# A change to a kernel

A Trainium2 kernel in raw Bass. Each change is traced through the code before it is run; then its result is given, and at the end why.

## The inputs

From the reference program:

~~~python
kernel_name = 'mk_decoder_postln_d1_seqx_r8_9e42a9'
~~~

The reference program's inputs, by name, type and shape:

~~~text
x: float32 [8, 128, 512]
ctx_4096: float32 [8, 128, 512]
L0_attn_scales_q: float32 [4, 4096]
L0_attn_scales_k: float32 [4, 1024]
L0_attn_scales_v: float32 [4, 1024]
L0_attn_scales_o: float32 [32, 512]
L0_attn_qw_q: int32 [512, 4096]
L0_attn_qw_k: int32 [512, 1024]
L0_attn_qw_v: int32 [512, 1024]
L0_attn_qw_o: int32 [4096, 512]
L0_xattn_Wq: float32 [512, 512]
L0_xattn_bq: float32 [512]
L0_xattn_Wk: float32 [512, 512]
L0_xattn_bk: float32 [512]
L0_xattn_Wv: float32 [512, 512]
L0_xattn_bv: float32 [512]
L0_ffn_weight: float32 [512, 512]
L0_ffn_lora_A: float32 [8, 512, 16]
L0_ffn_lora_B: float32 [8, 16, 512]
L0_ffn_gw1: float32 [32, 512]
L0_ffn_gb1: float32 [32]
L0_ffn_ln_gamma: float32 [32]
L0_ffn_ln_beta: float32 [32]
L0_ffn_gw2: float32 [8, 32]
L0_ffn_gb2: float32 [8]
~~~

## The kernel

This version passes the check below. Parts that the changes do not touch are left out, as marked.

~~~python
from contextlib import ExitStack
import numpy as np
import concourse.bass as bass
from concourse import mybir
F32 = mybir.dt.float32
F32R = mybir.dt.float32r
BF16 = mybir.dt.bfloat16
I32 = mybir.dt.int32
U32 = mybir.dt.uint32
ALU = mybir.AluOpType
ACT = mybir.ActivationFunctionType
AX = mybir.AxisListType
P = 128
NB = 8
T = NB * P
D = 512
KC = D // P
NKV = 8
QPK = 4
NT = 2 + QPK
HALF = T // 2
LOW = P // 2
SC = 2 * (P + LOW)
BPH = NB // 2
ZERO = 8.0
SCALE = 1.0 / float(np.sqrt(P))
NEG = -3.0e38
XH = 16
XD = D // XH
XSCALE = 1.0 / float(np.sqrt(XD))
E = 8
R = 16
ER = E * R
GH = 4 * E
CAPACITY = float(int(3.0 * T / E))
ALPHA = 1.0 / R
EPS = 1e-5
# ... lines 38 to 44 stand in the diff
POOL_WEIGHTS = [0, 1, 2]
ACT_WEIGHTS = [3, 4, 5]
ARENA = 32768
HEADS_AT = 20480
OUTS = QPK * KC
RING = 3
LAST = 2 * NKV - 1
PRODUCTS = (
    "G0 G1 G2 G3 G4 G5 G6 G7 G8 O0 G9 O1 G10 G11 G12 G13 O2 O3 G14 G15 G16 O4 O5 G17 O6 G18 G19 O7 G20 O8 G21 "
    "O9 G22 G23 O10 O11 O12 O13 O14 O15").split()
FIRST_TILES = [0, 2, 3, 4, 5, 1]
FIRST_SUMS = "0.1 0.2 2.1 0.3 2.2 3.1 2.3 3.2 4.1 3.3 4.2 5.1 4.3 5.2 1.1 5.3 1.2 1.3".split()
TURNS = "V T0 T1 W0 T2 T3 W1".split()
def wait(eng, sem, value):
    if isinstance(value, int) and value <= 0:
        return
    eng.wait_ge(sem, value)
def build(nc, t, out):
    with ExitStack() as ctx:
        def sb(name, shape, dt=F32):
            return ctx.enter_context(nc.sbuf_tensor(name, shape, dt))
        def sem(name):
            return ctx.enter_context(nc.semaphore(name))
        with ExitStack() as first:
            x_hi = first.enter_context(nc.sbuf_tensor("x_hi", [P, KC, T], F32R))
            x_lo = first.enter_context(nc.sbuf_tensor("x_lo", [P, KC, T], F32R))
        late = sb("late", [P, 2 * KC * T])
        with ExitStack() as first:
            w_sb = first.enter_context(nc.sbuf_tensor("w_sb", [P, NT, KC, P], F32R))
        w_area = sb("w_area", [P, NT * KC * P])
        y = sb("y", [P, NB, D])
        consts = sb("consts", [P, 2 * P + 8 * P])
        ident = consts[:, 0:P]
        ident_b = sb("ident_b", [P, P], BF16)
        mask_b = sb("mask_b", [P, 7 * LOW], BF16)
        small = sb("small", [P, 512])
        scales = sb("scales", [P, NKV * NT * KC])
        out_scales = sb("out_scales", [P, NKV * OUTS])
        wo_sb = sb("wo_sb", [P, QPK, D], F32R)
        minus_ident = sb("minus_ident", [P, P], F32R)
        with ExitStack() as first:
            first.enter_context(nc.sbuf_tensor("before_heads", [P, HEADS_AT], F32))
            heads_hi = first.enter_context(nc.sbuf_tensor("heads_hi", [P, 2, QPK, HALF], F32R))
            heads_lo = first.enter_context(nc.sbuf_tensor("heads_lo", [P, 2, QPK, HALF], F32R))
        arena = sb("arena", [P, ARENA])
        at = [0]
        def carve(*shape, base=None):
            n = int(np.prod(shape))
            if base is not None:
                at[0] = base
            a = at[0]
            at[0] += n
            assert at[0] <= ARENA, at[0]
            v = arena[:, a:a + n]
            if len(shape) == 2:
                return v.rearrange("p (a b) -> p a b", b=shape[1])
            if len(shape) == 3:
                return v.rearrange("p (a b c) -> p a b c", b=shape[1], c=shape[2])
            return v
        w_int = carve(NT * KC * P).bitcast(I32).rearrange("p (c g n) -> p c g n", c=NT, g=KC)
        wo_int = carve(QPK * D).bitcast(I32).rearrange("p (h n) -> p h n", h=QPK)
        q_t = carve(QPK, T)
        q_blocks = q_t.rearrange("p a b -> p (a b)").rearrange("p (b l h m q) -> p b l h m q", b=NB, l=2, h=2, m=2)
        k_t = carve(T)
        v_sb = carve(NB, P)
        raw = carve(RING, HALF)
        turned = carve(2, HALF)
        raw_cos = carve(2, HALF)
        probs = carve(2, 2 * SC)
        probs_t = carve(2 * SC)
        out_part = carve(2, HALF)
        assert at[0] <= HEADS_AT - KC * HALF, at[0]
        k2_halves = [carve(KC, HALF, base=HEADS_AT - KC * HALF), late[:, 3072:3072 + KC * HALF].rearrange("p (a b) -> p a b", b=HALF)]
        def scale_of(j, c, g):
            return scales[:, bass.ds((NT * KC) * j + (KC * c + g), 1)]
        def out_scale_of(j, u):
            return out_scales[:, bass.ds(OUTS * j + u, 1)]
        def y_of(half, nt):
            return y[:, half * BPH:(half + 1) * BPH, nt * P:(nt + 1) * P]
        mask = consts[:, P:2 * P]
# ... lines 125 to 134 left out
        def score_part(i):
            return slice(P * i, P * i + P) if i < 2 else slice(2 * P + LOW * (i - 2), 2 * P + LOW * (i - 1))
# ... lines 137 to 145 left out
        def low_tokens(b):
            start = P * b + LOW * (b % 2)
            return slice(start, start + LOW)
# ... lines 149 to 159 left out
        xs = carve(NB, XH * P, base=0)
# ... lines 161 to 167 left out
        x_max = late[:, 0:XH * P]
# ... lines 169 to 221 left out
        ps = ctx.enter_context(nc.psum_tensor("ps", [P, 8, 512], F32))
# ... lines 223 to 292 left out
        scored2 = sem("scored2")
        scores2_copied = sem("scores2_copied")
        scores2_copied_too = sem("scores2_copied_too")
# ... lines 296 to 329 left out
        def wait_weights(eng, j, c):
            if j == 0:
                wait(eng, w_ready, place(0, c) + 1)
            elif c in ACT_WEIGHTS:
                wait(eng, act_w_ready, len(ACT_WEIGHTS) * (j - 1) + ACT_WEIGHTS.index(c) + 1)
            else:
                wait(eng, w_ready, NT + len(POOL_WEIGHTS) * (j - 1) + POOL_WEIGHTS.index(c) + 1)
        def wait_all_weights(eng, j):
            wait(eng, w_ready, NT + len(POOL_WEIGHTS) * j)
            wait(eng, act_w_ready, len(ACT_WEIGHTS) * j)
# ... lines 340 to 343 left out
        def wait_out_read(eng, p, u):
            if out_by_act(u):
                wait(eng, out_scaled, KC * p + u // KC + 1)
            else:
                wait(eng, out_added, DVE_TILES * QPK * p + dve_index(u) + 1)
        def scaled_count(p, c, g):
            if p == 0:
                return FIRST_SUMS.index(f"{c}.{g}") + 1
            return (GROUPS - NT) * p + (KC - 1) * c + g
        def summed_count(p, c):
            return scaled_count(p, c, KC - 1)
        def place(p, c):
            return FIRST_TILES.index(c) if p == 0 else c
        def product_bank(name):
            return product_ps[PRODUCTS.index(name) % 4]
        def first_bank(u):
            return first_ps[(KC * place(0, u // KC) + u % KC) % len(first_ps)]
        def group_bank(p, u):
            if p == 0:
                return banks[first_bank(u)]
            return product_bank(f"G{u}")
        def raw_of(p, c):
            return raw_first[:, c, :] if p == 0 else raw[:, c % RING, :]
        def wait_group_read(eng, p, u):
            if u % KC == 0:
                wait(eng, act_scaled, NT * p + place(p, u // KC) + 1)
            else:
                wait(eng, dve_scaled, scaled_count(p, u // KC, u % KC))
        def out_bank(p, u):
            if p == LAST - 1:
                return banks[(1, 2, 7)[u % 3]]
            if p == LAST:
                return product_ps[u % 4]
            return product_bank(f"O{u}")
        def wait_turn_bank(f, name):
            at, body = TURNS.index(name) - 1, f
            while body >= -1:
                if at < 0:
                    at, body = at + len(TURNS), body - 1
                if TURNS[at] == "V" and -1 <= body < LAST:
                    wait(nc.tensor, v_ready, body + 2)
                    return
                if TURNS[at][0] == "W" and body >= 0:
                    wait(nc.tensor, heads_ready, BPH * body + 2 * int(TURNS[at][1:]) + 2)
                    return
                if TURNS[at][0] == "T" and body >= 0:
                    wait(nc.tensor, probs_t_ready, BPH * body + int(TURNS[at][1:]) + 1)
                    return
                at -= 1
        def wait_product_bank(f, name):
            if f == -1:
                u = int(name[1:])
                before = KC * place(0, u // KC) + u % KC - len(first_ps)
                if before >= 0:
                    wait_group_read(nc.tensor, 0, KC * FIRST_TILES[before // KC] + before % KC)
                return
            at, body = PRODUCTS.index(name) - 4, f
            while body >= 0:
                if at < 0:
                    at, body = at + len(PRODUCTS), body - 1
                    continue
                kind, u = PRODUCTS[at][0], int(PRODUCTS[at][1:])
                if kind == "G" and body < LAST:
                    wait_group_read(nc.tensor, body + 1, u)
                    return
                if kind == "O" and body >= 1:
                    wait_out_read(nc.tensor, body - 1, u)
                    return
                at -= 4
            bank = (0, 1, 2, 7)[PRODUCTS.index(name) % 4]
            places = [KC * c + g for c in FIRST_TILES for g in range(KC)]
            wait_group_read(nc.tensor, 0, [u for u in places if first_bank(u) == bank][-1])
        def att_bank(b):
            return banks[6 if b % 2 == 0 else 4]
        def x_cut_bank(g):
            return banks[6 if g % 2 == 0 else 5]
        def turn_y_bank(b):
            return banks[(1, 2, 7)[b % 3]] if b < BPH else banks[5 + b % 2]
        def turn2_bank(layer, b):
            if layer == 1:
                return banks[5]
            return banks[3 + b % 2] if b < BPH else banks[5 + b % 2]
        def proj2_bank(i):
            if i < KC:
                return banks[0]
            if i < 2 * KC:
                return banks[(3, 4, 0, 1)[i - KC]]
# ... lines 431 to 437 stand in the diff
            return RT * (p - 1) + ROPE_TILES.index(c)
        def wait_ring(eng, p, c):
            if p == 0:
                return
            if c == RING + 1:
                wait(eng, v_turned, p + 1)
            elif c >= RING:
                wait(eng, cos_done, rope_index(p, c - RING) + 1)
                wait(eng, sin_done, rope_index(p, c - RING) + 1)
            elif p > 1:
                wait(eng, cos_done, rope_index(p - 1, c + RING) + 1)
                wait(eng, sin_done, rope_index(p - 1, c + RING) + 1)
        @block.sync
        def _(sp):
            def load_x(half, g):
                sp.dma_start(x_stage[:, half, g, :],
                             t["x_t"][:, g, half * HALF:(half + 1) * HALF]).then_inc(x_in[half][g], 16)
            def load_first_w(c):
                sp.dma_start(w_int[:, c], t["qkv"][0][:, c]).then_inc(w_first_in[c], 16)
            load_x(0, 0)
            load_first_w(0)
            for g in range(1, KC):
                load_x(0, g)
            sp.dma_start(scales[:, :], t["qkv_scales"]).then_inc(scales_in, 16)
            load_first_w(2)
            load_first_w(3)
            sp.dma_start(consts[:, :], t["consts"]).then_inc(consts_in, 16)
            for c in FIRST_TILES[3:]:
                load_first_w(c)
            def load_wo_piece(j, k):
                if k == 0:
                    wait(sp, wo_ready, QPK * j)
                if k < QPK:
                    sp.dma_start(wo_int[:, k, :], t["o"][j][:, k, :]).then_inc(wo_in, 16)
            def load_w_pieces(j, tiles):
                if 0 in tiles:
                    wait_all_weights(sp, j - 1)
                for c in tiles:
                    sp.dma_start(w_int[:, c], t["qkv"][j][:, c]).then_inc(w_in, 16)
            def turn(p, c):
                wait(sp, dve_scaled, summed_count(p, c))
                i = rope_index(p, c)
                if i > 1:
                    wait(sp, rotated, RT + i - 1)
                for a, b in ((0, 64), (64, 0)):
                    sp.dma_start(turned[a:a + 64, i % 2, :], raw[b:b + 64, c % RING, :]).then_inc(turned_in[i % 2], 16)
            def turn_first(c):
                wait(sp, dve_scaled, summed_count(0, c))
                i = ROPE_TILES.index(c)
                for a, b in ((0, 64), (64, 0)):
                    sp.dma_start(turned_first[a:a + 64, i, :], raw_first[b:b + 64, c, :]).then_inc(first_turned_in[i], 16)
            turn_first(0)
            load_x(1, 0)
            load_x(1, 1)
            turn_first(2)
            load_x(1, 2)
            load_x(1, 3)
            for c in ROPE_TILES[2:]:
                turn_first(c)
            for k in range(QPK):
                load_wo_piece(0, k)
            load_w_pieces(1, range(NT))
            sp.dma_start(out_scales[:, :], t["o_scales"]).then_inc(out_scales_in, 16)
            sp.dma_start(bias_qk[:, :], t["bias_qk"]).then_inc(params_in, 16)
            sp.dma_start(gw2_t[:, :], t["gw2_t"]).then_inc(params_in, 16)
            sp.dma_start(params[:, :], t["params"].partition_broadcast(P)).then_inc(params_in, 16)
            W_PIECES = [(0, 1), (2,), (3,), (4,), (5,)]
            def first_phase(j):
                for k, c in enumerate(ROPE_TILES):
                    turn(2 * j + 1, c)
                    if j == 0 and k < BPH:
                        sp.dma_start(y[:, 2 * k:2 * k + 2, :], t["x"][:, 2 * k:2 * k + 2, :]).then_inc(y_in, 16)
                    if j in (1, 2) and k < KC:
                        half = slice((j - 1) * HALF, j * HALF)
                        sp.dma_start(ctx_t[:, k, half], t["ctx_t"][:, k, half]).then_inc(ctx_in, 16)
            def second_phase(j):
                for k, c in enumerate(ROPE_TILES):
                    turn(2 * j + 2, c)
                    load_wo_piece(j + 1, k)
                    if j + 2 < NKV:
# ... lines 518 to 539 left out
        def _(pool):
# ... lines 541 to 554 left out
            def rotate(p, c):
# ... lines 556 to 560 left out
                dst = by_block(k_t[:, half * HALF:(half + 1) * HALF]) if c == 0 else q_out(c - 2, half)
                nc.gpsimd.tensor_tensor(dst, by_block(raw_cos[:, i % 2, :]), by_block(turned[:, i % 2, :]),
                                        ALU.add).then_inc(rotated, 1)
            def add_part(p, u):
# ... lines 565 to 567 left out
                dst = y_of(p % 2, u % KC)
                nc.gpsimd.tensor_tensor(dst, by_tile(out_part[:, k % 2, :]), dst, ALU.add).then_inc(part_added, 1)
# ... lines 570 to 612 left out
            def first_cos(c):
                i = ROPE_TILES.index(c)
# ... lines 615 to 617 left out
            def first_sin(c):
                i = ROPE_TILES.index(c)
# ... lines 620 to 622 left out
            def first_total(c):
                i = ROPE_TILES.index(c)
                wait(pool, first_cos_done[i], 1)
                wait(pool, first_sin_done[i], 1)
                dst = by_block(k_t[:, 0:HALF]) if c == 0 else q_out(c - 2, 0)
                nc.gpsimd.tensor_tensor(dst, by_block(cos_first[:, i, :]), by_block(turned_first[:, i, :]),
# ... lines 629 to 647 left out
            def inverse_deviation(layer, first, count):
                nonlocal groups
                groups += 1
                pool.wait_ge(tile_stats, layer * NB + first + count)
                nc.gpsimd.tensor_scalar(var_eps[:, first:first + count], mean_var[:, first:first + count, 1], EPS, 1.0,
                                        ALU.add, ALU.mult).then_inc(eps_added, 1)
                pool.wait_ge(eps_added, groups)
                nc.gpsimd.tensor_tensor(rstd[:, first:first + count], var_eps[:, first:first + count],
                                        minus_half[:, 0:count], ALU.pow).then_inc(rstd_ready, 1)
# ... lines 657 to 662 left out
            for first, count in LN_GROUPS[1]:
                inverse_deviation(1, first, count)
            pool.wait_ge(gate_var, 1)
            nc.gpsimd.tensor_tensor(g_rstd, g_var, minus_half[:, :], ALU.pow).then_inc(gate_rstd, 1)
            for first, count in LN_GROUPS[2]:
                inverse_deviation(2, first, count)
        @block.scalar
        def _(act):
            def cut_x(half, g):
                act.wait_ge(x_in[half][g], 16)
                nc.scalar.activation(x_hi[:, g, half * HALF:(half + 1) * HALF],
                                     x_stage[:, half, g, :], ACT.Copy).then_inc(x_hi_ready, 1)
            def first_weights(c):
                act.wait_ge(w_first_in[c], 16)
                nc.scalar.activation(w_sb[:, c], w_int[:, c], ACT.Copy, bias=-ZERO).then_inc(w_ready, 1)
# ... lines 678 to 682 left out
            def scale_group(p, c):
                wait(act, group_done, GROUPS * p + KC * place(p, c) + 1)
                wait_ring(act, p, c)
                nc.scalar.activation(raw_of(p, c), group_bank(p, KC * c), ACT.Copy,
# ... lines 687 to 696 left out
            def seed_mask(n):
# ... lines 698 to 700 left out
                nc.scalar.activation(score_ps[s][:, 0:SC], mask_of(s), ACT.Copy).then_inc(mask_seeded, 1)
            def normalise(n):
                s = n % BPH
                wait(act, inv_ready, n + 1)
                for i in range(QPK):
                    part = probs_part(n, i)
                    last = nc.scalar.activation(part, part, ACT.Copy, scale=row_inv[:, s, i:i + 1])
                last.then_inc(probs_ready, 1)
            def copy_probs(n):
                part = slice(2 * P, 6 * P) if n % 2 else slice(0, 2 * P)
                wait(act, probs_turned, n + 1)
                wait(act, pv_done, n // 2)
                nc.scalar.activation(probs_t[:, part], turn_ps[:, 0:4 * P if n % 2 else 2 * P], ACT.Copy).then_inc(probs_t_ready, 1)
            def copy_heads(n):
                p, b = n // BPH, n % NB
                half, q = b // BPH, slice((b % BPH) * P, (b % BPH + 1) * P)
                wait(act, pv_done, n // 2 + 1)
                wait(act, out_done, OUTS * (p - 1))
                nc.scalar.activation(heads_by_block(heads_hi[:, half, :, q]), heads_of(n), ACT.Copy).then_inc(heads_hi_ready, 1)
            def scale_out(p, u):
# ... lines 721 to 723 left out
                nc.scalar.activation(out_part[:, k % 2, :], out_bank(p, u), ACT.Copy,
                                     scale=out_scale_of(p // 2, u)).then_inc(out_scaled, 1)
            def copy_v(p):
# ... lines 727 to 729 left out
                nc.scalar.activation(v_sb[:, half * BPH:(half + 1) * BPH, :].rearrange("p b d -> p (b d)"),
                                     turn_ps[:, :], ACT.Copy).then_inc(v_ready, 1)
            def copy_k2(i):
                n, half = i % KC, i // (2 * KC)
                act.wait_ge(proj2_done, UNIT_ORDER.index(i) + 1)
                nc.scalar.activation(k2_halves[half][:, n, :], proj2_bank(i), ACT.Identity,
                                     bias=bias_qk[:, 4 + n:5 + n]).then_inc(proj2_copied, 1)
            def convert(j, c):
                wait(act, w_in, 16 * NT * j)
                wait(act, group_done, GROUPS * (2 * j - 1) + KC * (c + 1))
                nc.scalar.activation(w_sb[:, c], w_int[:, c], ACT.Copy, bias=-ZERO).then_inc(act_w_ready, 1)
            def convert_wo(j, h):
                wait(act, wo_in, 16 * QPK * (j + 1))
                wait(act, out_done, OUTS * (2 * j - 1) + KC * (h + 1))
                nc.scalar.activation(wo_sb[:, h, :], wo_int[:, h, :], ACT.Copy, bias=-ZERO).then_inc(wo_ready, 1)
# ... lines 745 to 781 left out
                exp(1)
                norm(0)
                copy_values()
                seed(3)
                scale_groups(3)
                exp(2)
                outs(3)
                copy_turned(0)
                norm(1)
                seed(4)
                scale_groups(4)
                in_weights(3)
                copy_turned(1)
                norm(2)
                exp(3)
                copy_head(0)
                copy_head(1)
                outs(7)
                scale_groups(5)
                norm(3)
                copy_turned(2)
                weights(0)
                seed(5)
                copy_turned(3)
                weights(1)
                in_weights(4)
                outs(11)
                in_weights(5)
                weights(2)
                copy_head(2)
                copy_head(3)
                weights(3)
                outs(15)
            def copy_x_lo(g):
                act.wait_ge(x_cut, g + 1)
                nc.scalar.activation(x_lo[:, g, HALF:], x_cut_bank(g), ACT.Copy).then_inc(x_lo_ready, 1)
            first_weights(2)
            scale_group(0, 0)
            first_weights(3)
            scale_group(0, 2)
            first_weights(4)
            act.wait_ge(consts_in, 16)
            nc.scalar.activation(minus_ident[:, :], ident, ACT.Copy, scale=-1.0).then_inc(mask_ready, 1)
            scale_group(0, 3)
            first_weights(5)
            nc.scalar.activation(ident_b[:, :], ident, ACT.Copy).then_inc(mask_ready, 1)
            scale_group(0, 4)
            first_weights(1)
            cut_x(1, 0)
            scale_group(0, 5)
            cut_x(1, 1)
            scale_group(0, 1)
            cut_x(1, 2)
            copy_x_lo(0)
            cut_x(1, 3)
            copy_x_lo(1)
            nc.scalar.activation(mask_b[:, 0:4 * LOW].rearrange("p (a k) -> p a k", k=P), mask.unsqueeze(1).broadcast_to([P, 2, P]),
                                 ACT.Copy).then_inc(mask_ready, 1)
            nc.scalar.activation(mask_b[:, 4 * LOW:7 * LOW].rearrange("p (a k) -> p a k", k=LOW),
                                 mask[:, 0:LOW].unsqueeze(1).broadcast_to([P, 3, LOW]), ACT.Copy).then_inc(mask_ready, 1)
            copy_x_lo(2)
            copy_x_lo(3)
            copy_v(0)
            phase(0)
            act.wait_ge(out_scales_in, 16)
            for f in range(1, LAST):
                phase(f)
            act.wait_ge(params_in, 48)
            def copy_y(b):
                act.wait_ge(y_turned, b + 1)
                nc.scalar.activation(y[:, b, :], turn_y_bank(b), ACT.Copy).then_inc(y_ready, 1)
            def copy_x_t(layer, b, dst):
                act.wait_ge(x_turned, layer * NB + b + 1)
                at = b if layer == 1 else b % BPH
                nc.scalar.activation(dst[:, :, at * P:(at + 1) * P],
                                     turn2_bank(layer, b).rearrange("p (c q) -> p c q", c=KC), ACT.Copy).then_inc(x_t_ready, 1)
            def copy_q2(i):
                n, half = i % KC, i // (2 * KC + KC)
                act.wait_ge(proj2_done, UNIT_ORDER.index(i) + 1)
                nc.scalar.activation(q2_halves[half][:, n, :], proj2_bank(i), ACT.Identity,
                                     bias=bias_qk[:, n:n + 1]).then_inc(proj2_copied, 1)
            def copy_scores2(b):
                act.wait_ge(scored2, b + 1)
                part = slice(0, 2 if b in SHARED else 4)
                nc.scalar.activation(xs[:, SLOT[b], 0:512 * part.stop], scores2_banks(b)[:, part, :].rearrange("p a n -> p (a n)"),
                                     ACT.Copy).then_inc(scores2_copied, 1)
            def exps2(b):
                act.wait_ge(shifted2, b + 1)
                nc.scalar.activation(xs[:, SLOT[b], :], xs[:, SLOT[b], :], ACT.Exp, scale=XSCALE).then_inc(exp2_done, 1)
            def seed_bias(b):
                i = 4 * KC + b
                wait(act, proj2_copied, i - 2)
                nc.scalar.activation(proj2_bank(i), bias_v, ACT.Copy).then_inc(bias_seeded, 1)
            def copy_v2(b):
                i = 4 * KC + b
                act.wait_ge(proj2_done, UNIT_ORDER.index(i) + 1)
                nc.scalar.activation(v2[:, b, :], proj2_bank(i), ACT.Copy).then_inc(proj2_copied, 1)
            n = BPH * LAST
            exps(n)
            seed_mask(n + 2)
            scale_out(LAST - 1, 3)
            copy_k2(0)
            exps(n + 1)
            seed_mask(n + 3)
            normalise(n)
            scale_out(LAST - 1, 7)
            normalise(n + 1)
            copy_probs(n)
            exps(n + 2)
            copy_probs(n + 1)
            exps(n + 3)
            copy_k2(1)
            copy_heads(n)
            normalise(n + 2)
            copy_heads(n + 1)
            scale_out(LAST - 1, 11)
            normalise(n + 3)
            copy_probs(n + 2)
            scale_out(LAST - 1, 15)
            copy_probs(n + 3)
            copy_k2(2)
            copy_y(0)
            copy_heads(n + 2)
            copy_heads(n + 3)
            copy_y(1)
            copy_y(2)
            copy_y(3)
            copy_k2(3)
            copy_x_t(0, 0, x2_halves[0])
            copy_x_t(0, 1, x2_halves[0])
            scale_out(LAST, 3)
            copy_x_t(0, 2, x2_halves[0])
            copy_x_t(0, 3, x2_halves[0])
            scale_out(LAST, 7)
            scale_out(LAST, 11)
            scale_out(LAST, 15)
            copy_q2(4)
            wait(act, part_added, QPK * 2 * NKV)
            for b in range(BPH):
                copy_y(BPH + b)
            for i in range(5, 8):
                copy_q2(i)
            for b in range(BPH):
                copy_x_t(0, BPH + b, x2_halves[1])
            for b in range(BPH):
                copy_scores2(b)
            act.wait_ge(params_in, 64)
            copy_k2(8)
            copy_k2(9)
            exps2(0)
            copy_k2(10)
            exps2(1)
            copy_k2(11)
            exps2(2)
            copy_q2(12)
            exps2(3)
            for i in range(13, 16):
                copy_q2(i)
            for b in range(BPH):
                copy_scores2(BPH + b)
            copy_v2(0)
            seed_bias(3)
            act.wait_ge(apart2_ready, 1)
            nc.scalar.activation(x_c, x_c, ACT.Exp, scale=XSCALE).then_inc(factor2_ready, 1)
            exps2(4)
            copy_v2(1)
            seed_bias(4)
            exps2(5)
            exps2(6)
# ... lines 951 to 957 left out
            def copy_att(b):
                act.wait_ge(pv2_done, b + 1)
                wait(act, att_turned, b - 1)
                nc.scalar.activation(att_t[:, b % 2, :], att_bank(b), ACT.Copy).then_inc(att_copied, 1)
# ... lines 962 to 972 left out
            for k in range(2):
                act.wait_ge(hid_turned, 1)
                nc.scalar.activation(hid_t[0:GH, k * 512:(k + 1) * 512], banks[6 + k][0:GH, :], ACT.Copy).then_inc(hid_t_ready, 1)
            act.wait_ge(diff_ready, 1)
            nc.scalar.activation(g_e2, g_diff, ACT.Exp).then_inc(e2_ready, 1)
            for k in range(2):
                act.wait_ge(tmp_turned, 1)
                nc.scalar.activation(tmp_t[:, k * 512:(k + 1) * 512], banks[6 + k], ACT.Copy).then_inc(tmp_t_ready, 1)
        @block.vector
        def _(dve):
            def cut_x(half, g):
                part = slice(half * HALF, (half + 1) * HALF)
                dve.wait_ge(x_hi_ready, KC * half + g + 1)
                nc.vector.tensor_tensor(x_lo[:, g, part], x_stage[:, half, g, :], x_hi[:, g, part].bitcast(F32),
# ... lines 987 to 1000 left out
            def maxima(n):
                s, bank = n % BPH, score_ps[n % 2]
                wait(dve, scored, n + 1)
                nc.vector.tensor_reduce(neg_max[:, s, 0:2], bank[:, 0:2 * P].rearrange("p (h k) -> p h k", k=P),
                                        AX.X, ALU.max, negate=True)
                nc.vector.tensor_reduce(neg_max[:, s, 2:4], bank[:, 2 * P:SC].rearrange("p (h k) -> p h k", k=LOW),
                                        AX.X, ALU.max, negate=True).then_inc(max_done, 1)
# ... lines 1008 to 1011 left out
            def cut_heads(n):
                b = n % NB
                half, q = b // BPH, slice((b % BPH) * P, (b % BPH + 1) * P)
# ... lines 1015 to 1017 left out
            def add_out(p, u):
# ... lines 1019 to 1021 left out
                dst = y_of(p % 2, u % KC)
                nc.vector.scalar_tensor_tensor(dst, by_tile(out_bank(p, u)), out_scale_of(p // 2, u), dst,
# ... lines 1024 to 1078 left out
            def first_cos(c):
                i = ROPE_TILES.index(c)
# ... lines 1081 to 1083 left out
            def first_sin(c):
                i = ROPE_TILES.index(c)
                wait(dve, first_turned_in[i], 32)
                nc.vector.tensor_tensor(by_pair(turned_first[:, i, :]), by_pair(turned_first[:, i, :]),
                                        every_pair(sin_of(c)), ALU.mult).then_inc(first_sin_done[i], 1)
            def first_total(c):
                i = ROPE_TILES.index(c)
                wait(dve, first_cos_done[i], 1)
                wait(dve, first_sin_done[i], 1)
                nc.vector.tensor_tensor(q_out(c - 2, 0), by_block(cos_first[:, i, :]), by_block(turned_first[:, i, :]),
                                        ALU.add).then_inc(rotated, 1)
            for name in FIRST_SUMS:
                first_sum(name)
            first_sin(3)
            first_total(3)
            first_cos(5)
            first_sin(4)
            first_total(4)
            first_sin(5)
            first_total(5)
            phase(0)
            dve.wait_ge(y_in, 16 * BPH)
            dve.wait_ge(out_scales_in, 16)
            for f in range(1, LAST):
                phase(f)
            rstds = 0
            def layernorm_stats(layer, first, count, after=None, value=0):
                for b in range(first, first + count):
                    if after is not None:
                        dve.wait_ge(after, value + b + 1)
                    nc.vector.bn_stats(stats[:, b, :], y[:, b, :]).then_inc(stats_done, 1)
                dve.wait_ge(rstd_ready, rstds)
                for b in range(first, first + count):
                    dve.wait_ge(stats_done, layer * NB + b + 1)
                    nc.vector.bn_aggr(mean_var[:, b, :], stats[:, b, :]).then_inc(tile_stats, 1)
            def layernorm_apply(layer, first, count):
                nonlocal rstds
                rstds += 1
                dve.wait_ge(rstd_ready, rstds)
                dve.wait_ge(tile_stats, layer * NB + first + count)
                for b in range(first, first + count):
                    nc.vector.tensor_scalar(y[:, b, :], y[:, b, :], mean_var[:, b, 0:1], rstd[:, b:b + 1],
                                            ALU.subtract, ALU.mult).then_inc(normed, 1)
            def outs_before(*products):
                for u in products:
                    add_out(LAST - 1, u)
            n = BPH * LAST
            maxima(n)
            maxima(n + 1)
            outs_before(0, 1, 2)
            inverse(n)
            outs_before(4)
            inverse(n + 1)
            outs_before(5, 6, 8)
            maxima(n + 2)
            outs_before(9)
            inverse(n + 2)
            maxima(n + 3)
            outs_before(10)
            cut_heads(n)
            inverse(n + 3)
            cut_heads(n + 1)
            outs_before(12, 13, 14)
            cut_heads(n + 2)
            cut_heads(n + 3)
            layernorm_stats(0, 0, 2, y_ready)
            layernorm_apply(0, 0, 2)
            layernorm_stats(0, 2, 2, y_ready)
            layernorm_apply(0, 2, 2)
            for u in range(OUTS):
                if not out_by_act(u):
                    add_out(LAST, u)
            for first, count in LN_GROUPS[0][2:]:
                layernorm_stats(0, first, count, y_ready)
                layernorm_apply(0, first, count)
            soft_steps = 0
            def step(ins):
                nonlocal soft_steps
                soft_steps += 1
                ins.then_inc(soft_step, 1)
                dve.wait_ge(soft_step, soft_steps)
            def over_groups(v):
                return v.unsqueeze(1).broadcast_to([P, 16, P])
# ... lines 1167 to 1173 stand in the diff
                                      ).then_inc(scores2_copied_too, 1)
            def maximum2(h):
                for b in range(BPH * h, BPH * (h + 1)):
# ... lines 1177 to 1184 stand in the diff
                step(nc.vector.tensor_tensor(x_max, xs[:, SLOT[b], :], xs[:, SLOT[first], :] if b == first + 1 else x_max,
# ... lines 1186 to 1191 stand in the diff
                first = BPH * h
                for b in range(first + 1, first + BPH):
                    dve.wait_ge(exp2_done, b + 1)
                    step(nc.vector.tensor_tensor(x_sum, xs[:, SLOT[b], :], xs[:, SLOT[first], :] if b == first + 1 else x_sum,
                                                 ALU.add))
                fold(x_sum, ALU.add, x_s[h])
            maximum2(0)
            shift(0)
            add_exps(0)
            maximum2(1)
            step(nc.vector.tensor_tensor(x_m[1], x_m[1], x_m[0], ALU.max))
            nc.vector.tensor_tensor(x_c, x_m[0], x_m[1], ALU.subtract).then_inc(apart2_ready, 1)
            shift(1)
            dve.wait_ge(factor2_ready, 1)
            step(nc.vector.tensor_tensor(x_s[0], x_s[0], x_c, ALU.mult))
            add_exps(1)
            step(nc.vector.tensor_tensor(x_s[1], x_s[1], x_s[0], ALU.add))
            step(nc.vector.reciprocal(x_r[1], x_s[1]))
            step(nc.vector.tensor_tensor(x_r[0], x_r[1], x_c, ALU.mult))
            def weigh(b):
                nc.vector.tensor_tensor(by_group(xs[:, SLOT[b], :]), by_group(xs[:, SLOT[b], :]), over_groups(x_r[b // BPH]),
                                        ALU.mult).then_inc(weights2_ready, 1)
            def add_attended(b):
                dve.wait_ge(att_turned, b + 1)
                nc.vector.tensor_tensor(y[:, b, :].rearrange("p (d h) -> p d h", h=XH),
                                        banks[7].rearrange("p (h d) -> p d h", h=XH),
                                        y[:, b, :].rearrange("p (d h) -> p d h", h=XH), ALU.add).then_inc(attended2, 1)
            def add_main(b):
                dve.wait_ge(main_done, b + 1)
                nc.vector.tensor_tensor(y[:, b, :], banks[3 + b % 2], y[:, b, :], ALU.add).then_inc(main_added, 1)
            dve.wait_ge(normed, NB)
            weigh(0)
            weigh(1)
            for b in range(2, NB):
                weigh(b)
                add_attended(b - 2)
                if b % 2 == 1:
                    layernorm_stats(1, b - 3, 2, attended2)
                elif b > 2:
                    layernorm_apply(1, b - 4, 2)
            add_attended(6)
            layernorm_apply(1, 4, 2)
            add_attended(7)
            layernorm_stats(1, 6, 2, attended2)
            layernorm_apply(1, 6, 2)
            steps = 0
            def then(ins):
                nonlocal steps
                steps += 1
                ins.then_inc(gate_step, 1)
                dve.wait_ge(gate_step, steps)
            def tiles_of(v, n):
                return v.unsqueeze(1).broadcast_to([P, NB, n])
            def across(v, n):
                return v.unsqueeze(2).broadcast_to([P, NB, n])
            dve.wait_ge(params_in, 64)
            def first_products(k):
                count = min(3, NB - 3 * k)
                return ps[:, k, 0:count * (GH + ER)].rearrange("p (b c) -> p b c", b=count), slice(3 * k, 3 * k + count), count
            for k in range(3):
                products, tiles, count = first_products(k)
                dve.wait_ge(hidden_done, tiles.stop)
                ins = nc.vector.tensor_tensor(hid[:, tiles, :], products[:, :, 0:GH],
                                              gb1_b.unsqueeze(1).broadcast_to([P, count, GH]), ALU.add)
            then(ins)
            then(nc.vector.tensor_reduce(g_mean, hid, AX.X, ALU.add))
            then(nc.vector.tensor_scalar(g_mean, g_mean, 1.0 / GH, None, ALU.mult))
            then(nc.vector.tensor_tensor(hid, hid, across(g_mean, GH), ALU.subtract))
            then(nc.vector.tensor_tensor(hid_sq, hid, hid, ALU.mult))
            then(nc.vector.tensor_reduce(g_var, hid_sq, AX.X, ALU.add))
            nc.vector.tensor_scalar(g_var, g_var, 1.0 / GH, EPS, ALU.mult, ALU.add).then_inc(gate_var, 1)
            add_main(0)
            dve.wait_ge(gate_rstd, 1)
            then(nc.vector.tensor_tensor(hid, hid, across(g_rstd, GH), ALU.mult))
            then(nc.vector.tensor_tensor(hid, hid, tiles_of(gamma_b, GH), ALU.mult))
            then(nc.vector.tensor_tensor(hid, hid, tiles_of(beta_b, GH), ALU.add))
            nc.vector.tensor_scalar(hid, hid, 0.0, None, ALU.max).then_inc(hid_ready, 1)
            add_main(1)
            add_main(2)
            dve.wait_ge(gates_done, 1)
# ... lines 1272 to 1279 left out
            for k in range(2):
                ins = nc.vector.tensor_tensor(onehot[:, :, k * E:(k + 1) * E], tiles_of(numbers, E),
# ... lines 1282 to 1290 left out
            for k in range(2):
                ins = nc.vector.tensor_tensor(gated[:, :, k * E:(k + 1) * E], onehot[:, :, k * E:(k + 1) * E],
# ... lines 1293 to 1298 left out
            for k in range(3):
                products, tiles, count = first_products(k)
                nc.vector.tensor_tensor(tmp[:, tiles, :].rearrange("p b (e r) -> p b e r", r=R),
                                        products[:, :, GH:].rearrange("p b (e r) -> p b e r", r=R),
                                        w_exp[:, tiles, :].unsqueeze(3).broadcast_to([P, count, E, R]),
                                        ALU.mult).then_inc(tmp_ready, 1)
            add_main(4)
            for k, (first, count) in enumerate(LN_GROUPS[2]):
                for b in range(first, first + count):
# ... lines 1308 to 1315 left out
                dve.wait_ge(lora_added, min(first + count, APART))
                if first + count > APART:
                    dve.wait_ge(main_added, first + count)
                layernorm_stats(2, first, count)
# ... lines 1320 to 1323 left out
        def _(pe):
            def project(p, c, g):
# ... lines 1326 to 1332 left out
                for k, part in enumerate((x_hi, x_lo)):
                    mm = nc.tensor.matmul(group_bank(p, u), w_sb[:, c, g, :],
                                          part[:, g, half * HALF:(half + 1) * HALF],
                                          start=(k == 0), stop=(k == 1))
                mm.then_inc(group_done, 1)
            def scores(n):
# ... lines 1339 to 1345 left out
                for i in range(QPK):
                    low = i >= 2
                    queries = q_blocks[:, b, b % 2 if low else 1 - b % 2, i % 2].rearrange("p m q -> p (m q)")
                    keys = k_t[:, low_tokens(b) if low else slice(b * P, (b + 1) * P)]
# ... lines 1350 to 1370 left out
            def weigh_v(pair):
# ... lines 1372 to 1379 left out
                for i in range(2):
                    rows = slice(LOW * i, LOW * (i + 1))
# ... lines 1382 to 1384 left out
            def project_out(p, u):
# ... lines 1386 to 1401 left out
                for k, part in enumerate((heads_hi, heads_lo)):
                    mm = nc.tensor.matmul(out_bank(p, u), wo_sb[:, h, nt * P:(nt + 1) * P], part[:, half, h, :],
# ... lines 1404 to 1469 left out
            def stay_busy(count):
                for _ in range(count):
                    nc.tensor.matmul(banks[6][:, 0:7 * LOW], mask_b[:, 0:P], mask_b[:, :],
                                     start=True, stop=True)
            def cut_x(g):
                pe.wait_ge(x_hi_ready, KC + g + 1)
                wait(pe, x_lo_ready, KC + g - 1)
                part = slice(HALF, T)
                nc.tensor.matmul(x_cut_bank(g), ident, x_stage[:, 1, g, :], start=True, stop=False)
                nc.tensor.matmul(x_cut_bank(g), minus_ident[:, :], x_hi[:, g, part], start=False, stop=True).then_inc(x_cut, 1)
# ... lines 1480 to 1518 left out
            def scores2(b):
                wait_scores2_copied(pe, b - 1)
                half, tokens = b // BPH, slice((b % BPH) * P, (b % BPH + 1) * P)
                for n in range(KC):
                    for i in range(4):
                        rows = slice(XD * i, XD * i + XD)
                        mm = nc.tensor.matmul(scores2_banks(b)[:, i, n * P:(n + 1) * P], k2_halves[half][rows, n, tokens],
                                              q2_halves[half][rows, n, tokens], start=True, stop=True)
                mm.then_inc(scored2, 1)
# ... lines 1528 to 1624 left out
            def attend(b):
# ... lines 1626 to 1628 left out
                for n in range(KC):
                    for i in range(4):
                        h = 4 * n + i
                        mm = nc.tensor.matmul(att_bank(b)[32 * i:32 * i + 32, n * P:(n + 1) * P], v2[:, b, h * XD:(h + 1) * XD],
                                              xs[:, SLOT[b], (KC * i + n) * P:(KC * i + n + 1) * P], start=True, stop=True)
# ... lines 1634 to 1789 left out
~~~

## The check

Each version is built for the chip and then run in the instruction-level simulator with its race detector on. The run must end, and the outputs must be finite and agree with the reference within bounds. A version can fail by a data race, a semaphore race, a deadlock, NaN or inf, wrong values, a read of memory that it has not written, or a refusal by the build. The simulator fills memory that was never written with NaN and refuses most reads of bytes that still belong to an earlier tile.

## Change 1, to the kernel above

~~~diff
--- before.py
+++ after.py
@@ -38,7 +38,8 @@
 LN_GROUPS = [[(0, 2), (2, 2), (4, 2), (6, 2)], [(0, 2), (2, 2), (4, 2), (6, 2)], [(0, 2), (2, 2), (4, 2), (6, 1), (7, 1)]]
 UNITS = 24
 UNIT_ORDER = list(range(UNITS))
-SHARED = [0, 1, 4, 5]
+SHARED = [0, 1, 4]
+READ_TOO = [0, 1, 4, 5, 6, 7]
 SLOT = [4, 5, 6, 7, 0, 1, 2, 3]
 APART = 5
 ROPE_TILES = [0, 2, 3, 4, 5]
@@ -431,7 +432,7 @@
             return banks[i % 3]
         def wait_scores2_copied(eng, count):
             wait(eng, scores2_copied, count)
-            wait(eng, scores2_copied_too, len([b for b in range(count) if b in SHARED]))
+            wait(eng, scores2_copied_too, len([b for b in READ_TOO if b < count]))
         def scores2_banks(b):
             return ps[:, 4 * (b % 2):4 * (b % 2) + 4, :]
         def rope_index(p, c):
@@ -1167,7 +1168,9 @@
             def by_group(v):
                 return v.rearrange("p (g q) -> p g q", q=P)
             def fold(v, op, dst):
-                step(nc.vector.tensor_reduce(dst, v.rearrange("p (g q) -> p q g", q=P), AX.X, op))
+                for n in (1024, 512, 256):
+                    step(nc.vector.tensor_tensor(v[:, 0:n], v[:, 0:n], v[:, n:2 * n], op))
+                step(nc.vector.tensor_tensor(dst, v[:, 0:P], v[:, P:2 * P], op))
             def copy_half(b):
                 dve.wait_ge(scored2, b + 1)
                 nc.vector.tensor_copy(xs[:, SLOT[b], 1024:2048], scores2_banks(b)[:, 2:4, :].rearrange("p a n -> p (a n)")
@@ -1177,8 +1180,19 @@
                     if b in SHARED:
                         copy_half(b)
                 for b in range(BPH * h + 1, BPH * (h + 1)):
-                    maximum_with(h, b)
+                    if b in READ_TOO and b not in SHARED:
+                        maximum_from_banks(h, b)
+                    else:
+                        maximum_with(h, b)
                 fold(x_max, ALU.max, x_m[h])
+            def maximum_from_banks(h, b):
+                first = BPH * h
+                if b == first + 1:
+                    wait_scores2_copied(dve, b)
+                dve.wait_ge(scored2, b + 1)
+                nc.vector.tensor_tensor(x_max, scores2_banks(b).rearrange("p a n -> p (a n)"),
+                                        xs[:, SLOT[b - 1], :] if b == first + 1 else x_max, ALU.max).then_inc(scores2_copied_too, 1)
+                dve.wait_ge(scores2_copied_too, READ_TOO.index(b) + 1)
             def maximum_with(h, b):
                 first = BPH * h
                 wait_scores2_copied(dve, b + 1)
@@ -1186,6 +1200,7 @@
                                              ALU.max))
             def shift(h, *tiles):
                 for b in tiles or range(BPH * h, BPH * (h + 1)):
+                    dve.wait_ge(scores2_copied, b + 1)
                     nc.vector.tensor_tensor(by_group(xs[:, SLOT[b], :]), by_group(xs[:, SLOT[b], :]), over_groups(x_m[h]),
                                             ALU.subtract).then_inc(shifted2, 1)
             def add_exps(h):
~~~

### Trace

1. The hunks, in order.
- Constants: `SHARED` loses tile 5; `READ_TOO = [0, 1, 4, 5, 6, 7]` is new.
- `wait_scores2_copied`: the `scores2_copied_too` target now counts `READ_TOO`.
- `fold`: one strided `tensor_reduce` becomes four `tensor_tensor` steps, the first three in place on `x_max` or `x_sum`.
- `maximum2`: tiles in `READ_TOO` but not in `SHARED` (5, 6, 7) go to the new `maximum_from_banks`, which reads PSUM banks, `xs` and `x_max`, and increments `scores2_copied_too`.
- `shift`: a new wait on `scores2_copied`.

2. Constants and ACT. `copy_scores2(b)` takes `slice(0, 2 if b in SHARED else 4)`. For b = 5 it now copies four banks into all 2048 columns of `xs[:, 1]`, since `SLOT[5]` = 1. DVE no longer runs `copy_half(5)`. Every slot is still filled: 0, 1 and 4 by two engines, the others by ACT. The upper half of slot 1 is arena columns 3072 to 4095, which overlaps the old `wo_int`. The projections finished before this phase, and ACT already wrote the neighbouring slots whole. No missing write appears.

3. Counts of `scores2_copied_too`. DVE increments it in the order 0, 1, then 4, then 5, 6, 7, giving 1, 2, 3, 4, 5, 6. `READ_TOO.index(b) + 1` gives 4, 5, 6 for 5, 6, 7. For count = 5 the helper asks for 3; for 6 it asks for 4; for 8 it asks for 6. Only DVE increments it, and each new read is followed by its own wait, so each value has one meaning. The counts close.

4. Does the larger target stop PE? `scores2(6)` waits with count 5: copies 0 to 4 and `too` >= 3. `scores2(7)` waits with count 6: copies through 5 and `too` >= 4, which is the maximum of tile 5. That maximum needs `scored2` >= 6, `scores2_copied` >= 5 and `too` >= 3. None of these needs `scores2(7)`. The maximum of 6 needs `scored2` >= 7, and that of 7 needs 8. Before this, DVE needs `exp2_done` 1 to 4 in `add_exps(0)`, and ACT issues `exps2(0)` to `exps2(3)` ahead of `copy_scores2(4)`. No cycle is visible. The PE ordering and its other waits are left out.

5. Later writers of these banks. `copy_v2(0)` uses `banks[16 % 3]`, bank 1, one of those the maximum of 6 reads. The projection's wait is among the lines left out; if it calls the helper with count 7, the target is 5 and covers the read. `seed_bias(3)` also writes bank 1, after `proj2_copied` >= 17, hence after that projection. No fault can be drawn from the printed lines.

6. `fold`. `v` has 2048 columns, 16 groups of 128. Folding 1024, 512 and 256 leaves 256 columns, and the last step adds or maximises columns 0:128 with 128:256. That combines all 16 groups for each q, as the reduction did. In-place output equals the first input element by element, and the second input is disjoint. `step` waits on each instruction, so the same-engine read-after-write warning for DVE is met. `dst` is used elsewhere as a `tensor_tensor` operand beside `x_c`, so its shape fits. Neither folded buffer is needed afterwards in the printed code.

7. Operands of `maximum_from_banks`. For b = 5, `in0` is banks 4 to 7 viewed as 2048 columns, and `in1` is `xs[:, SLOT[4], :]`, slot 0. Only one tensor input is in PSUM, which the Trainium skill's PSUM page allows for VectorE. The view matches the one `copy_scores2` reads. Slot 0 needs ACT's lower half (`scores2_copied` >= 5) and DVE's upper half (`too` >= 3); `wait_scores2_copied(dve, 5)` gives both. For 6 and 7, `in1` is `x_max`, complete at 4 and 5 by the closing wait. Data dependencies close.

8. `shift`. The maximum of 5, 6 and 7 no longer waits for their ACT copies. `shift(1)` modifies those `xs` slots, so it needs them. The added wait asks for 6, 7 and 8, one tile at a time, before each subtraction. For tile 4 the value 5 is already met, and its DVE half was waited for in step 7. This closes the question of stale `xs`.

9. Do two engines use one PSUM bank at once? ACT runs `act.wait_ge(scored2, b + 1)` and reads `part` 0:4. DVE runs `dve.wait_ge(scored2, b + 1)` and reads all four banks.
- b = 5: banks 4 to 7. ACT starts once copy 4 is behind it and `scored2` reaches 6. DVE waits for copies 0 to 4 (`scores2_copied` >= 5) and `scored2` >= 6. Nothing asks for copy 5.
- b = 6: banks 0 to 3. DVE waits for `too` >= 4 and `scored2` >= 7; ACT for `scored2` >= 7. Nothing asks for copy 6.
- b = 7: banks 4 to 7, with `scored2` >= 8 on both sides and again no wait between them.
Both accesses cover all 128 partitions, so every quadrant is shared.

10. Could a read against a read be harmless? The Trainium skill's PSUM page says that two engines on one bank and quadrant at once raise `PSUM_COLLISION`, ScalarE read with VectorE read included, and that colliding readers mostly get wrong data. The old sharing kept to different banks: ACT 0:2, DVE `[:, 2:4, :]`. For tiles 2, 3, 6 and 7 the old DVE maximum read `xs` after `wait_scores2_copied(dve, b + 1)`. Both guards are gone for 5, 6 and 7. The new `shift` wait comes after the bank reads and does not separate them.

11. Likelihood of overlap. Each access streams 2048 columns, above 1.7 microseconds on ACT at one element per cycle, and both engines are released by the same `scored2` value when they are idle. If DVE is late at b = 5, PE still holds `scores2(7)` until that read is done, so 7 releases both engines together unless ACT is itself behind. Overlap is likely at one tile at least, and nothing excludes it.

12. Weighing. Counts, folds, `xs` ordering and operand legality close. The remaining fault is the unordered same-bank access by ACT and DVE for tiles 5, 6 and 7, first possible at tile 5. Plain read-read pairs are no value hazard, so a pass remains possible if only pairs with a write are compared. By the bank rule, the forecast is a PSUM bank conflict.

Verdict before the run: it fails with a data race (chance of passing: 40 in 100).

### Result

The version failed with a data race.

~~~text
PsumBankConflict: PSUM bank conflict (core 0): DVE READ(ps) and the earlier Activation READ(ps) both use PSUM bank 4, partitions 0-31, and nothing orders them: the earlier instruction is Activation instruction #995 and engine DVE is only synchronized with Activation instructions through #994.
Prior Instruction I-3655 : ACT Activation wait:S[scored2]>=6 out=[dt.float32@arena_set+2048:[[32768, 128], [1, 2048]]] in=[dt.float32@ps_set+2048:[[4096, 128], [1, 2048]], 0, 1, 0] func=ActivationFunctionType.Copy  update:S[scores2_copied]++1
Current Instruction I-5766 : DVE TensorTensor wait:S[scored2]>=6 out=[dt.float32@late_set:[[8192, 128], [1, 2048]]] in=[dt.float32@ps_set+2048:[[4096, 128], [1, 2048]], dt.float32@arena_set:[[32768, 128], [1, 2048]]] op=AluOpType.max  update:S[scores2_copied_too]++1
~~~

## Trying a fix

Step 9 found this fault. Activation #995 is `copy_scores2(5)`; the DVE maximum of tile 5 is synchronized through #994 only, and both read bank 4. Tiles 6 and 7 repeat it. A wait for `scores2_copied` at `b + 1`, before the bank read, orders all three.

~~~diff
--- before.py
+++ after.py
@@ -1191,4 +1191,5 @@
                     wait_scores2_copied(dve, b)
                 dve.wait_ge(scored2, b + 1)
+                dve.wait_ge(scores2_copied, b + 1)
                 nc.vector.tensor_tensor(x_max, scores2_banks(b).rearrange("p a n -> p (a n)"),
                                         xs[:, SLOT[b - 1], :] if b == first + 1 else x_max, ALU.max).then_inc(scores2_copied_too, 1)
~~~

DVE still takes tiles 5, 6 and 7 from the banks, but only after ACT's copy of the same tile. Copy 5 needs no maximum, copy 6 follows it, and copy 7 needs only the maximum of 5 through `scores2(7)`, so no cycle arises. The counts stay. The main risk is the left-out wait before the projection into bank 1: if it does not cover the maximum of 6, a second conflict shows. The helper likely covers it. Chance of passing: 81 in 100.

The patched version passed the check.

The run confirms that the copy-first wait passes this check, though the patched version was not run on a chip. It cures the fault: for tiles 5, 6 and 7 ACT's bank read ends before DVE's begins. It gives up their overlap, while the direct bank reads and the new `fold` stay. The forecast's "The helper likely covers it" guessed at left-out PE lines.

## Why change 1 failed

The rule comes from the message and from the Trainium skill's PSUM page: two engines may not access one bank and quadrant with nothing ordering them, and a read against a read counts. Before the change, the engines split tile 5 into banks 4 and 5 for Activation and 6 and 7 for DVE, and the maxima of 5, 6 and 7 read `xs`, after the copies.

On a chip. A chip is exposed too: the page reports `PSUM_COLLISION` and mostly wrong data for colliding ScalarE and VectorE readers. Whether these two would overlap in time was not run.

The trace in hindsight. Steps 9 and 10 decided it: one `scored2` release, the same four banks, and no wait for copy 5.

Step 12 is false in "Plain read-read pairs are no value hazard": the PSUM page says that colliding readers mostly get wrong data, as step 10 had stated.

Step 10 is false in "Both guards are gone for 5, 6 and 7": only tile 5 had the bank split; tiles 6 and 7 lost only the other guard, a maximum that read `xs` after the wait.

Step 11 is false in "so 7 releases both engines together": of the maxima of 5, 6 and 7, `scores2(7)` waits only for that of 5, and a late DVE still has the maximum of 6 to run first.

Step 2 is false in "Every slot is still filled: 0, 1 and 4 by two engines": those are tiles; their slots are 4, 5 and 0. It is also false in "ACT already wrote the neighbouring slots whole": of slot 1's neighbours, slot 2 was written whole, but slot 0 holds tile 4, of which ACT writes only the lower half.

The result settles that two reads are compared. Steps 4 and 5 leaned on left-out PE lines, and step 2 on a guess about finished projections; the patched version's pass shows no fault there. With the patch, the `shift` wait of step 8 is already met for tiles 5, 6 and 7. The rest of step 11's overlap estimate remains untested.

To carry over. When a change lets a second engine access PSUM, for instance by reading the banks directly instead of an SBUF copy, check that something orders it with every other engine's access to the same bank and 32-partition quadrant, even when both only read.
